# A change to a kernel

A Trainium2 kernel in raw Bass. Each change is traced through the code before it is run; then its result is given, and at the end why.

## The inputs

From the reference program:

~~~python
kernel_name = 'mk_adaln_ffn_d2_seqx_r8_c1b74d'
~~~

The reference program's inputs, by name, type and shape:

~~~text
x: float32 [16, 128, 128]
cond_256: float32 [16, 32]
L0_cond_Wqkv: float32 [384, 128]
L0_cond_bqkv: float32 [384]
L0_cond_Wout: float32 [128, 128]
L0_cond_bout: float32 [128]
L0_cond_Wc1: float32 [128, 160]
L0_cond_bc1: float32 [128]
L0_cond_Wc2: float32 [16, 128]
L0_cond_bc2: float32 [16]
L0_cond_We1: float32 [128, 32]
L0_cond_be1: float32 [128]
L0_cond_We2: float32 [128, 128]
L0_cond_be2: float32 [128]
L0_cond_ln_g: float32 [128]
L0_cond_ln_b: float32 [128]
L0_ffn_w_q: float32 [128, 2048]
L0_ffn_bn_gamma: float32 [2048]
L0_ffn_bn_beta: float32 [2048]
L0_ffn_keys: float32 [8, 32, 2, 128]
L0_ffn_down_embed: float32 [1024, 128]
L0_ffn_up_embed: float32 [1024, 128]
L1_cond_rms_w: float32 [128]
L1_cond_wg_W: float32 [128, 8]
L1_cond_wg_b: float32 [8]
L1_cond_gg_W: float32 [32, 8]
L1_cond_gg_b: float32 [8]
L1_cond_W1: float32 [8, 128, 256]
L1_cond_b1: float32 [8, 256]
L1_cond_W2: float32 [8, 256, 256]
L1_cond_b2: float32 [8, 256]
L1_cond_W3: float32 [8, 256, 128]
L1_cond_b3: float32 [8, 128]
L1_ffn_Wg: float32 [128, 8]
L1_ffn_W1: float32 [8, 128, 512]
L1_ffn_b1: float32 [8, 512]
L1_ffn_W2: float32 [8, 512, 128]
L1_ffn_b2: float32 [8, 128]
~~~

## The kernel

This version passes the check below. Parts that the changes do not touch are left out, as marked.

~~~python
from contextlib import ExitStack
import numpy as np
import concourse.bass as bass
from concourse import mybir
F32 = mybir.dt.float32
U32 = mybir.dt.uint32
ALU = mybir.AluOpType
ACT = mybir.ActivationFunctionType
AX_X = mybir.AxisListType.X
P = 128
B = 16
NH, HD = 16, 8
CD = 32
FG = 4
FIELD = 0.3 * 0.7
PH = 8
NK = 32
NE = 8
M1 = 256
FF = 512
# ... lines 21 to 27 stand in the diff
COLS_R = dict(bv=128, bc2=16, be2=128, ln_g=128, ln_b=128, wgb=8, ggb=8)
COLS_8 = dict(b3=128, b2f=128)
def columns(widths):
    at, n = {}, 0
    for name, w in widths.items():
# ... lines 33 to 42 stand in the diff
            "cov", "T0", "T1", "vareps0", "T2", "vareps1", "T3", "vareps2", "vareps3",
            "scale0", "ka0", "scale1", "ka1", "scale2", "ka2", "scale3", "ka3", "weff1", "sim_bias"]
def program(nc, xtok, xT, pA, pL, pC, pR, p8, wq, wqT, down, up, w1, w2, w3, f1, f2, out):
    A_AT, A_N = columns(COLS_A)
    L_AT, L_N = columns(COLS_L)
# ... lines 48 to 51 left out
    with ExitStack() as ctx:
        def sb(name, shape, dt=F32):
            return ctx.enter_context(nc.sbuf_tensor(name, shape, dt))
        def sem(name):
            return ctx.enter_context(nc.semaphore(name))
        x_all = sb("x_all", [P, B, P])
        x1T_all = sb("x1T_all", [P, TOK])
# ... lines 59 to 67 left out
        ident = sb("ident", [P, P])
        weff = sb("weff", [P, 512])
        sim_bias = sb("sim_bias", [P, 512])
        gate_bias = sb("gate_bias", [P, B, NE])
        iota8 = sb("iota8", [P, NE])
        mhalf = sb("mhalf", [P, B])
# ... lines 74 to 79 left out
        def part(n):
            used[0] += n
            assert used[0] <= 2 * RING * 1024
            return flat[:, used[0] - n:used[0]]
        wq_sb = part(2048)
        wqT_sb = part(2048)
# ... lines 86 to 92 stand in the diff
        cpack = part(C_N)
        rows = part(R_N)
        gate_rhs, gate_rows, ones = part(P), part(NE), part(P)
        hidb, fas = part(B), part(B)
        mx4 = part(16)
        tl, ec, cden, zden, rz_att = part(NH), part(NH), part(NH), part(NH), part(NH)
        o_n = part(P)
        v_stage = part(P)
        field_a, field_b, fpT, fa = part(P), part(P), part(B), part(P)
        small = part(32)
        o_sum, x1_sum = part(B), part(B)
# ... lines 104 to 110 stand in the diff
        def C(name):
            lo, hi = C_AT[name]
            return cpack[0:CD, lo:hi]
        def R(name, rows_=P):
            lo, hi = R_AT[name]
            return rows[0:rows_, lo:hi]
        S = [region[:, n, :] for n in range(RING)]
        E = [region[:, RING + n, :] for n in range(RING)]
# ... lines 119 to 124 left out
        dtop = sb("dtop", [P, PH, 8])
        etop = sb("etop", [P, PH, 8])
        zsum = sb("zsum", [P, PH])
        rz = [sb(f"rz{a}", [P, PH]) for a in range(2)]
        W_both = sb("W_both", [P, 2048])
# ... lines 130 to 137 stand in the diff
        x2T = sb("x2T", [P, 2 * P])
        square = sb("square", [P, P])
        ssq = sb("ssq", [P, 2])
        msq = sb("msq", [P, 2])
        rms = sb("rms", [P, 2])
# ... lines 143 to 160 left out
        banks = ctx.enter_context(nc.psum_tensor("banks", [P, 8, 512], F32))
        def bank(n, a=0, b=512):
            return banks[:, n, a:b]
        ld_a, ld_c, ld_r, ld_x0, ld_x, ld_wq, ld_wqT = (
            sem("ld_" + n) for n in ("a", "c", "r", "x0", "x", "wq", "wqT"))
        ld_w, ld_l = sem("ld_w"), sem("ld_l")
# ... lines 167 to 173 stand in the diff
        s_ec, s_cden = sem("s_ec"), sem("s_cden")
        s_S, s_mx, s_D, s_E, s_T, s_ET, s_pv = (sem("att_" + n) for n in ("S", "mx", "D", "E", "T", "ET", "pv"))
        s_zd, s_rz, s_on, s_os, s_ostore = sem("s_zd"), sem("s_rzatt"), sem("s_on"), sem("s_os"), sem("s_ostore")
        s_oTp, s_oT, s_x1p, s_x1 = sem("s_oTp"), sem("s_oT"), sem("s_x1p"), sem("s_x1")
        t_x1s, t_simp, t_simr, t_sim = sem("t_x1s"), sem("t_simp"), sem("t_simr"), sem("t_sim")
        topk = sem("topk")
        t_top, t_ez, t_zs, t_rz = (sem("t_" + n) for n in ("top", "ez", "zs", "rz"))
        t_Hp, t_G = sem("t_Hp"), sem("t_G")
        t_P, t_Tp, t_PT, t_x2p, t_x2, t_xst, t_ssq, t_trp, t_x2T = (
            sem("t_" + n) for n in ("P", "Tp", "PT", "x2p", "x2", "xst", "ssq", "trp", "x2T"))
        h_S, h_E, h_me, h_w = sem("h_S"), sem("h_E"), sem("h_me"), sem("h_w")
        e_h1, e_r1, e_h2, e_r2, e_hf, e_g = (sem("e_" + n) for n in ("h1", "r1", "h2", "r2", "hf", "g"))
        e_y, e_acc = sem("e_y"), sem("e_acc")
        g_msq, g_rms, g_g1p, g_lg, g_exp1, g_g2p, g_exp2 = (
            sem("g_" + n) for n in ("msq", "rms", "g1p", "lg", "exp1", "g2p", "exp2"))
        gate = sem("gate")
        g_cw, g_cwTp, g_cwT, g_bias, g_badd, g_cTp, g_cT = (
            sem("g_" + n) for n in ("cw", "cwTp", "cwT", "bias", "badd", "cTp", "cT"))
        tables = sem("tables")
        g_out = sem("g_out")
        def wait(eng, s, value):
            if not isinstance(value, int) or value > 0:
                eng.wait_ge(s, value)
        def col(ap, i):
            return ap[:, ds(i, 1)] if not isinstance(i, int) else ap[:, i:i + 1]
        def cols(ap, i, n=P):
            return ap[:, ds(i * n, n)] if not isinstance(i, int) else ap[:, i * n:(i + 1) * n]
# ... lines 201 to 206 left out
        def _(sp):
            sp.dma_start(apack, pA).then_inc(ld_a, 16)
            sp.dma_start(cpack[0:CD, :], pC).then_inc(ld_c, 16)
            sp.dma_start(x1T_all[:, 0:4 * P], xT[:, 0:4 * P]).then_inc(ld_x0, 16)
            sp.dma_start(rows, pR.broadcast_to([P, R_N])).then_inc(ld_r, 16)
            sp.dma_start(x1T_all[:, 4 * P:TOK], xT[:, 4 * P:TOK]).then_inc(ld_x, 16)
            sp.dma_start(lpack[:, :], pL).then_inc(ld_l, 16)
            sp.dma_start(ident[:, :], pA[:, A_AT["ident"][0]:A_AT["ident"][1]]).then_inc(ld_l, 16)
            sp.dma_start(epack[:, :], p8).then_inc(ld_l, 16)
            sp.dma_start(wq_sb, wq).then_inc(ld_wq, 16)
            sp.dma_start(wqT_sb, wqT).then_inc(ld_wqT, 16)
# ... lines 218 to 235 left out
            sp.wait_ge(g_out, 32 * NG)
        @block.gpsimd
        def _(pool):
            pool.memset(mhalf[:, :], -0.5).then_inc(pool_setup, 1)
            pool.memset(ones, 1.0).then_inc(pool_setup, 1)
# ... lines 241 to 255 stand in the diff
                pool.wait_ge(s_os, b + 1)
                pool.tensor_copy(cols(o_all, b), o_s).then_inc(s_ostore, 1)
            def stage_x(b):
                wait(pool, s_proj, b)
# ... lines 260 to 297 stand in the diff
                if h == 0:
                    pool.wait_ge(t_simr, t + 1)
                wait(pool, h_me, hs - RING + 1)
                pool.tensor_tensor(
                    S[h].rearrange("p (i j) -> p i j", i=NK),
                    sim[a][:, h, :].unsqueeze(2).broadcast_to([P, NK, NK]),
                    sim[a][:, PH + h, :].unsqueeze(1).broadcast_to([P, NK, NK]),
                    ALU.add).then_inc(h_S, 1)
            def weigh(t, a):
                pool.wait_ge(h_w, 8 * t + 8)
                pool.wait_ge(t_G, t + 1)
                pool.tensor_tensor(W[a], W[a], G[a], ALU.mult).then_inc(t_P, 1)
# ... lines 310 to 312 left out
            for c in range(4):
                pool.wait_ge(dve_norm, NORM_DVE.index(f"vareps{c}") + 1)
                pool.tensor_tensor(rstd[:, 4 * c:4 * c + 4], small[:, 4 * c:4 * c + 4], mhalf[:, 0:4],
                                   ALU.pow).then_inc(pool_norm, 1)
            def turn(g, peer, new, more=True):
# ... lines 318 to 324 left out
                if new:
                    keep_x2(t - 1, 1)
                    pool.wait_ge(g_msq, g)
                    pool.tensor_tensor(rms[:, :], msq[:, :], mhalf[:, 0:2], ALU.pow).then_inc(g_rms, 1)
# ... lines 329 to 348 left out
            turn(NG - 1, True, True, more=False)
            turn(NG, False, True, more=False)
        @block.tensor
        def _(pe):
            def mm(o, l, r, start=True, stop=True):
                return pe.matmul(o, l, r, start=start, stop=stop)
            pe.wait_ge(ld_a, 16)
            pe.wait_ge(ld_c, 16)
            pe.wait_ge(pool_setup, 4)
            mm(bank(7, 0, B), C("wc1c"), C("csT")).then_inc(pe_setup, 1)
            mm(bank(6, 0, B), C("we1T"), C("csT")).then_inc(pe_setup, 1)
# ... lines 360 to 470 stand in the diff
                mm(bank(2 + c), cov, U[:, 512 * c:512 * c + 512]).then_inc(pe_norm, 1)
            def variance(c):
                wait_norm(f"T{c}")
                for k in range(4):
                    m = mm(bank(2 + c, k, k + 1), T[:, P * (4 * c + k):P * (4 * c + k + 1)], ones[:, 0:1])
                m.then_inc(pe_norm, 1)
            def folded_keys(c):
                wait_norm(f"ka{c}")
                for k in range(4 * c, 4 * c + 4):
                    m = mm(bank(2 + c // 2, NK * (k % 8), NK * (k % 8) + NK), wqT_sb[:, P * k:P * k + P],
                           ka[:, NK * k:NK * k + NK])
# ... lines 482 to 484 left out
            mm(bank(7, 0, P), mean_bc, A("ident")).then_inc(pe_norm, 1)
            pe.wait_ge(s_x1, B)
            for t in range(B):
                if t % 4 == 0:
                    wait_norm(f"centred{t // 4}")
                m = mm(bank(6, 0, P), o_c[:, P * t:P * t + P], o_c[:, P * t:P * t + P],
# ... lines 491 to 496 stand in the diff
            cov_U(2)
            variance(1)
            cov_U(3)
            variance(2)
            mm(bank(7), ones, kb, start=True, stop=False)
# ... lines 502 to 507 left out
            mm(bank(7), x1neg, weff[:, :], start=False, stop=True).then_inc(pe_norm, 1)
            def key_scores(t, a):
# ... lines 510 to 512 left out
                mm(bank(6), x1s[a][:, :], weff[:, :]).then_inc(t_simp, 1)
            def expert_inputs(t, a, c):
# ... lines 515 to 517 left out
                mm(bank(c), x1s[a][:, :], downT[:, 512 * c:512 * c + 512]).then_inc(t_Hp, 1)
            def weights_T(t, a):
                pe.wait_ge(t_P, t + 1)
                if a == 1:
                    pe.wait_ge(t_G, min(t + 2, B) if isinstance(t, int) else t + 2)
# ... lines 523 to 526 left out
            def peer_out(t):
                pe.wait_ge(t_PT, t + 1)
                wait(pe, t_x2T, t)
                wait(pe, t_simr, min(t + 3, B) if isinstance(t, int) else t + 3)
# ... lines 531 to 533 left out
            def x2_T(t, a):
                pe.wait_ge(t_x2, t + 1)
                pe.transpose(bank(6, P, 2 * P), x2s[a][:, :], ident[:, :]).then_inc(t_trp, 1)
# ... lines 537 to 604 left out
            def turn(g, peer, new, old, more=True):
                t, G1, G2 = 2 * g, g - 1, g - 2
                for s in range(16):
# ... lines 608 to 659 left out
                    if s == 13 and more:
# ... lines 661 to 664 left out
                    if s == 14 and more:
# ... lines 666 to 670 left out
                turn(g, True, True, True)
            turn(NG - 1, True, True, True, more=False)
            turn(NG, False, True, True, more=False)
            turn(NG + 1, False, False, True, more=False)
        @block.scalar
# ... lines 676 to 699 stand in the diff
                act.activation(oT, bank(6, 144, 272), ACT.Copy, accum_out=col(o_sum, b)).then_inc(s_oT, 1)
            def out_x1(b):
                act.wait_ge(s_x1p, b + 1)
                act.activation(cols(x1T_all, b), bank(6, 144, 272), ACT.Identity, bias=A("bout"),
# ... lines 704 to 747 stand in the diff
                if h == 0:
                    act.wait_ge(t_top, t + 1)
                wait(act, h_w, hs - RING + 1)
                act.activation(E[h], S[h], ACT.Exp, bias=neg_max[a][:, h:h + 1]).then_inc(h_E, 1)
            def first_weights(t, a):
# ... lines 753 to 756 left out
                act.activation(W[a], E[0], ACT.Copy, scale=rz[a][:, 0:1]).then_inc(h_w, 1)
            def exp_top(t):
                act.wait_ge(t_top, t + 1)
                wait(act, t_zs, t)
                act.activation(etop[:, :, :], dtop[:, :, :], ACT.Exp).then_inc(t_ez, 1)
            def expert_inputs(t, a):
                act.wait_ge(t_Hp, 2 * t + 2)
                wait(act, t_P, t - 1)
                act.activation(G[a], banks[:, 0:2, :].rearrange("p c n -> p (c n)"),
                               ACT.Gelu_apprx_tanh).then_inc(t_G, 1)
            def weights_T(t):
                act.wait_ge(t_Tp, t + 1)
                wait(act, t_x2p, t)
                act.activation(PT[:, :], banks[:, 0:2, :].rearrange("p c n -> p (c n)"), ACT.Copy).then_inc(t_PT, 1)
            def load_table(function, n):
                wait(act, tables, n)
                act.activation(unused[:, :], ident[:, 0:1], function).then_inc(tables, 1)
# ... lines 774 to 777 left out
            def x2_T(t, a, Gn):
                act.wait_ge(t_trp, t + 1)
                wait(act, e_h1, 8 * Gn)
                act.activation(x2T[:, P * a:P * a + P], bank(6, P, 2 * P), ACT.Copy).then_inc(t_x2T, 1)
            def hidden2(Gn, e):
                act.wait_ge(e_h2, 8 * Gn + e + 1)
                wait(act, e_y, 16 * Gn + e - 1)
                for n in range(2):
                    m = act.activation(H2[e % 2][:, n, :], bank(3, 256 * n, 256 * n + 256), ACT.Relu,
                                       bias=L("b2", 2 * e + n, 2 * e + n + 1))
                m.then_inc(e_r2, 1)
            def sum_T(Gn):
                act.wait_ge(g_cTp, Gn + 1)
                wait(act, e_hf, 16 * Gn)
                act.activation(cT[:, :], bank(7, 0, 256), ACT.Copy).then_inc(g_cT, 1)
            def gate1_exp(Gn):
                act.wait_ge(g_lg, Gn + 1)
                act.activation(lexp[:, :, :], lg[:, :, :], ACT.Exp).then_inc(g_exp1, 1)
            def gate2_exp(Gn):
                act.wait_ge(g_g2p, Gn + 1)
                act.activation(lexp[:, :, :].rearrange("p a e -> p (a e)"), bank(7, 0, 16), ACT.Exp,
                               scale=-1.0).then_inc(g_exp2, 1)
            def hidden1(Gn, e):
                act.wait_ge(e_h1, 8 * Gn + e + 1)
                wait(act, e_h2, 8 * Gn + e - 1)
                for n in range(2):
                    m = act.activation(H1[e % 2][:, n, :], bank(2, 256 * n, 256 * n + 256), ACT.Relu,
                                       bias=L("b1", 2 * e + n, 2 * e + n + 1))
# ... lines 806 to 817 left out
            act.wait_ge(pe_norm, NORM_PE.index("var3") + 1)
            expert_inputs(0, 0)
            act.wait_ge(pe_norm, NORM_PE.index("weff0") + 1)
            act.activation(weff[:, 0:256], bank(2, 0, 256), ACT.Copy).then_inc(act_norm, 1)
# ... lines 822 to 827 left out
            def turn(g, peer, new, old, more=True):
                t, G1, G2 = 2 * g, g - 1, g - 2
                for s in range(16):
# ... lines 831 to 871 left out
                    if s == 14 and more:
# ... lines 873 to 877 left out
            turn(NG - 1, True, True, True, more=False)
            turn(NG, False, True, True, more=False)
            turn(NG + 1, False, False, True, more=False)
        @block.vector
        def _(v):
            def setup_done(name):
                v.wait_ge(dve_setup, DVE_SETUP.index(name) + 1)
# ... lines 885 to 903 stand in the diff
            v.bn_aggr(small[0:B, 6:8], small[0:B, 0:6]).then_inc(dve_setup, 1)
            setup_done("aggr")
            v.tensor_scalar(small[0:B, 8:9], small[0:B, 7:8], 1e-5, None, ALU.add).then_inc(dve_setup, 1)
            v.wait_ge(pool_setup, 5)
            v.tensor_scalar(field_b[0:B, :], field_a[0:B, :], small[0:B, 6:7], small[0:B, 9:10],
                            ALU.subtract, ALU.mult).then_inc(dve_setup, 1)
            setup_done("f3")
# ... lines 911 to 954 stand in the diff
                v.wait_ge(s_zd, b + 1)
                v.reciprocal(rz_att, zden).then_inc(s_rz, 1)
                v.wait_ge(s_rz, b + 1)
                v.tensor_tensor(o_n.rearrange("p (h d) -> p h d", d=HD), o9[:, :, 0:HD],
                                rz_att.unsqueeze(2).broadcast_to([P, NH, HD]), ALU.mult).then_inc(s_on, 1)
                v.wait_ge(s_on, b + 1)
                v.wait_ge(s_vs, b + 1)
                wait(v, s_oTp, b)
                wait(v, s_ostore, b)
# ... lines 964 to 970 stand in the diff
            attend(B - 1, False)
            def norm_done(name):
                v.wait_ge(dve_norm, NORM_DVE.index(name) + 1)
            v.wait_ge(s_oT, B)
            v.tensor_reduce(small[:, 16:17], o_sum, AX_X, ALU.add).then_inc(dve_norm, 1)
            norm_done("mean_col")
            v.tensor_scalar(mean_bc, ones, small[:, 16:17], 1.0 / TOK, ALU.mult, ALU.mult).then_inc(dve_norm, 1)
            v.wait_ge(s_ostore, B)
            v.wait_ge(pe_norm, NORM_PE.index("mean_row") + 1)
            for c in range(4):
                four = lambda ap: ap[:, 512 * c:512 * c + 512].rearrange("p (t n) -> p t n", t=4)
                v.tensor_tensor(four(o_c), four(o_all), bank(7, 0, P).unsqueeze(1).broadcast_to([P, 4, P]),
                                ALU.subtract).then_inc(dve_norm, 1)
            v.wait_ge(s_x1, B)
            v.tensor_reduce(small[:, 17:18], x1_sum, AX_X, ALU.add).then_inc(dve_norm, 1)
            norm_done("x1mean")
            v.tensor_scalar(x1neg, ones, small[:, 17:18], -1.0 / TOK, ALU.mult, ALU.mult).then_inc(dve_norm, 1)
            k3 = lambda ap: ap.rearrange("p (c k) -> p c k", k=NK)
            v.tensor_tensor(k3(kb), k3(A("keysT")), A("beta").unsqueeze(2).broadcast_to([P, 16, NK]), ALU.mult).then_inc(dve_norm, 1)
            v.wait_ge(ld_l, 48)
            v.tensor_scalar(L("wgr"), L("wgr"), L("rms"), None, ALU.mult).then_inc(dve_norm, 1)
            v.wait_ge(pe_norm, NORM_PE.index("cov") + 1)
            v.tensor_scalar(cov, bank(6, 0, P), 1.0 / TOK, None, ALU.mult).then_inc(dve_norm, 1)
            def products(c):
                v.wait_ge(pe_norm, NORM_PE.index(f"CU{c}") + 1)
                v.tensor_tensor(T[:, 512 * c:512 * c + 512], bank(2 + c), U[:, 512 * c:512 * c + 512],
                                ALU.mult).then_inc(dve_norm, 1)
            def variance(c):
                v.wait_ge(pe_norm, NORM_PE.index(f"var{c}") + 1)
                v.tensor_scalar(small[:, 4 * c:4 * c + 4], bank(2 + c, 0, 4), 1e-5, None, ALU.add).then_inc(dve_norm, 1)
            def scaled_keys(c):
                v.wait_ge(pool_norm, c + 1)
                v.tensor_tensor(scale_a[:, 4 * c:4 * c + 4], rstd[:, 4 * c:4 * c + 4], A("gamma", 4 * c, 4 * c + 4),
                                ALU.mult).then_inc(dve_norm, 1)
                norm_done(f"scale{c}")
                v.tensor_tensor(k3(ka[:, P * c:P * c + P]), k3(A("keysT", P * c, P * c + P)),
                                scale_a[:, 4 * c:4 * c + 4].unsqueeze(2).broadcast_to([P, 4, NK]), ALU.mult).then_inc(dve_norm, 1)
# ... lines 1008 to 1017 left out
            v.wait_ge(pe_norm, NORM_PE.index("weff1") + 1)
            v.tensor_copy(weff[:, 256:512], bank(3, 0, 256)).then_inc(dve_norm, 1)
            v.wait_ge(pe_norm, NORM_PE.index("sim_bias") + 1)
            v.tensor_copy(sim_bias[:, :], bank(7)).then_inc(dve_norm, 1)
            norm_done("sim_bias")
            def key_sums(t, a):
                v.wait_ge(t_simp, t + 1)
                wait(v, h_S, 8 * t - 8)
                v.tensor_tensor(sim[a][:, :, :].rearrange("p c k -> p (c k)"), bank(6), sim_bias[:, :],
                                ALU.add).then_inc(topk, 1)
# ... lines 1028 to 1033 left out
            def pair_sums():
                v.wait_ge(topk, 2)
                v.tensor_tensor(pairs[:, :, :, :],
                                top_keys[:, 0:PH, :].unsqueeze(3).broadcast_to([P, PH, 8, 8]),
                                top_keys[:, PH:16, :].unsqueeze(2).broadcast_to([P, PH, 8, 8]), ALU.add).then_inc(topk, 1)
            def top_pairs(t, a):
# ... lines 1040 to 1046 left out
                v.tensor_scalar(neg_max[a][:, :].unsqueeze(2), top[a][:, :, 0:1], -1.0, None, ALU.mult).then_inc(t_sim, 1)
# ... lines 1048 to 1050 left out
            def top_sums(t, a):
                v.wait_ge(t_ez, t + 1)
                v.tensor_reduce(zsum[:, :], etop[:, :, :], AX_X, ALU.add).then_inc(t_zs, 1)
                v.wait_ge(t_zs, t + 1)
                v.reciprocal(rz[a][:, :], zsum[:, :]).then_inc(t_rz, 1)
            def mask(t, a, h):
                hs = 8 * t + h
                v.wait_ge(h_E, hs + 1)
                v.scalar_tensor_tensor(E[h], S[h], top[a][:, h, 7:8], E[h], ALU.is_ge, ALU.mult).then_inc(h_me, 1)
            def add_weights(t, a, h):
                hs = 8 * t + h
                v.wait_ge(h_me, hs + 1)
                if h == 0:
                    v.wait_ge(t_rz, t + 1)
                    wait(v, t_Tp, t - 1)
                    v.tensor_scalar(W[a], E[h], rz[a][:, 0:1], None, ALU.mult).then_inc(h_w, 1)
                else:
                    v.wait_ge(h_w, hs)
                    v.scalar_tensor_tensor(W[a], E[h], rz[a][:, h:h + 1], W[a], ALU.mult, ALU.add).then_inc(h_w, 1)
            def add_peer(t, a):
# ... lines 1071 to 1074 left out
                v.tensor_tensor(x2s[a][:, :], bank(6, 0, P), tile_of(x_all, t), ALU.add).then_inc(t_x2, 1)
            def mean_square(Gn):
                v.wait_ge(t_ssq, 2 * Gn + 2)
                wait(v, g_rms, Gn)
                v.tensor_scalar(msq[:, :], ssq[:, :], 1.0 / P, 1e-6, ALU.mult, ALU.add).then_inc(g_msq, 1)
# ... lines 1080 to 1087 left out
            def logit_max():
                v.wait_ge(gate, 1)
                v.tensor_reduce(lmax[:, :], lg[:, :, :], AX_X, ALU.max).then_inc(gate, 1)
# ... lines 1091 to 1094 left out
            def exp_sum(Gn):
                v.wait_ge(g_exp1, Gn + 1)
                v.tensor_reduce(lsum[:, :], lexp[:, :, :], AX_X, ALU.add).then_inc(gate, 2)
# ... lines 1098 to 1265 left out
            turn(NG - 1, True, True, True, more=False)
            turn(NG, False, True, True, more=False)
            turn(NG + 1, False, False, True, more=False)
def kernel(**inputs):
    import numpy as _np
# ... lines 1271 to 1273 left out
    i = {k: _np.asarray(v) for k, v in inputs.items()}
    c0, f0, c1, f1 = (lambda n, p=p: i[p + n] for p in ("L0_cond_", "L0_ffn_", "L1_cond_", "L1_ffn_"))
    f32 = _np.float32
    def side(parts, widths):
        return _np.concatenate([_np.reshape(parts[n], (-1, w)) for n, w in widths.items()], axis=1)
    WT = c0("Wqkv").T
    bqkv = c0("bqkv")
    pos = _np.arange(P, dtype=f32)
    inv = _np.power(f32(10000.0), _np.repeat(_np.arange(0, P, 2, dtype=f32) / f32(P), 2))
# ... lines 1283 to 1289 stand in the diff
        keysT=f0("keys").transpose(3, 2, 0, 1)), COLS_A)
    pL = side(dict(
        b1=c1("b1").reshape(16, P).T, b2=c1("b2").reshape(16, P).T, bf=f1("b1").reshape(32, P).T,
        wgr=c1("wg_W"), rms=c1("rms_w"), wgf=f1("Wg")), COLS_L)
    pC = side(dict(wc1c=c0("Wc1")[:, P:].T, csT=i["cond_256"].T, we1T=c0("We1").T, ggW=c1("gg_W")), COLS_C)
    pR = side(dict(bv=bqkv[2 * P:], bc2=c0("bc2"), be2=c0("be2"), ln_g=c0("ln_g"), ln_b=c0("ln_b"),
                   wgb=c1("wg_b"), ggb=c1("gg_b")), COLS_R)
    p8 = side(dict(b3=c1("b3"), b2f=f1("b2")), COLS_8)
    x = i["x"]
    w_q = f0("w_q")
    arrays = dict(
        xtok=x, xT=x.reshape(TOK, P).T, pA=pA, pL=pL, pC=pC, pR=pR, p8=p8, wq=w_q,
        wqT=w_q.reshape(P, 16, P).transpose(2, 1, 0).reshape(P, 16 * P),
# ... lines 1303 to 1306 left out
    for name, a in arrays.items():
        a = _np.ascontiguousarray(a)
        maps[f"in_{name}"] = a
        args.append(nc.dram_tensor(f"in_{name}", a.shape, _mybir.dt.from_np(a.dtype), kind="ExternalInput").ap())
# ... lines 1311 to 1314 left out
~~~

## The check

Each version is built for the chip and then run in the instruction-level simulator with its race detector on. The run must end, and the outputs must be finite and agree with the reference within bounds. A version can fail by a data race, a semaphore race, a deadlock, NaN or inf, wrong values, a read of memory that it has not written, or a refusal by the build. The simulator fills memory that was never written with NaN and refuses most reads of bytes that still belong to an earlier tile. The race detector takes semaphore waits and drains, with what follows from them, as order. Queue order serves between TensorE's matmuls and transposes, except in the row-tile case below; on another engine it does not order a compute instruction's write after an earlier compute instruction's read, whatever the distance. It also counts as data races, when nothing orders them, two engines on one PSUM bank and 32-partition quadrant, reads included; two matmuls from different row tiles of one tiling mode into one bank and quadrant; and two Pool instructions in which different Q7 cores both read or both write the same 16 partitions, the cores being counted from each operand's start partition. A wait on an engine's compute instruction covers its earlier compute instructions. Most reads of SBUF or PSUM bytes last written under another tensor's name are refused, padding included.

## Change 1, to the kernel above

~~~diff
--- before.py
+++ after.py
@@ -21,7 +21,7 @@
 NG = B // 2
 TOK = B * P
 RING = 8
-COLS_A = dict(wqT=128, wkT=128, wvT=128, bq=1, bk=1, head_of=16, woT=128, wo=128, wc1T=128, wc2T=16,
+COLS_A = dict(wqT=128, wkT=128, wvT=128, bq=1, bk=1, head4=4, woT=128, wo=128, wc1T=128, wc2T=16,
               we2T=128, peT=128, ident=128, bout=1, bc1=1, be1=1, gamma=16, beta=16, keysT=512)
 COLS_L = dict(b1=16, b2=16, bf=32, wgr=8, rms=1, wgf=8)
 COLS_C = dict(wc1c=128, csT=16, we1T=128, ggW=8)
@@ -33,10 +33,10 @@
         at[name] = (n, n + w)
         n += w
     return at, n
-PE_SETUP = ["hid_bias", "field1", "gate_bias", "field2", "fpT", "U0", "field_scores", "U1", "faT", "U2", "U3"]
+PE_SETUP = ["hid_bias", "field1", "gate_bias", "field2", "fpT", "field_scores", "faT", "U0", "U1", "U2", "U3"]
 DVE_SETUP = ["consts", "gate_rhs", "hid_bias", "gate_rows", "gate_bias", "f2", "stats", "aggr", "vareps",
              "f3", "f4g", "f4b", "fpT", "field_max", "fa_recip", "fa", "faT"]
-ACT_SETUP = ["field1", "U0", "field_exp", "U1", "U2", "U3"]
+ACT_SETUP = ["field1", "field_exp", "U0", "U1", "U2", "U3"]
 NORM_PE = ["mean_row", "cov", "CU0", "CU1", "var0", "CU2", "var1", "CU3", "var2", "var3", "weff0", "weff1",
            "sim_bias"]
 NORM_DVE = ["mean_col", "mean_bc", "centred0", "centred1", "centred2", "centred3", "x1mean", "x1neg", "kb", "wgr",
@@ -86,7 +86,7 @@
         U = part(2048)
         o_all = part(TOK)
         qT, kT = part(P), part(P)
-        k_heads = part(2048)
+        k_heads, ka, kb = part(512), part(512), part(512)
         apack = part(A_N)
         v_aug = part(NH * 9)
         xTs, thT, o_s, oT = part(P), part(P), part(P), part(P)
@@ -104,7 +104,6 @@
         mean_bc, x1neg = part(P), part(P)
         cov = part(P)
         rstd, scale_a = part(B), part(B)
-        ka, kb = k_heads[:, 0:512], k_heads[:, 512:1024]
         def A(name, a=0, b=None):
             lo, hi = A_AT[name]
             return apack[:, lo + a:hi if b is None else lo + b]
@@ -130,8 +129,8 @@
         G_both = sb("G_both", [P, 2048])
         W = [W_both[:, 1024 * a:1024 * a + 1024] for a in range(2)]
         G = [G_both[:, 1024 * a:1024 * a + 1024] for a in range(2)]
-        D = [W_both[:, 512 * r:512 * r + 512] for r in range(FG)]
-        ET = [G_both[:, 512 * r:512 * r + 512] for r in range(FG)]
+        D = [W_both[:, 1024 * q:1024 * q + 1024] for q in range(2)]
+        ET = [G_both[:, 1024 * q:1024 * q + 1024] for q in range(2)]
         o_c, T = W_both[:, :], G_both[:, :]
         PT = sb("PT", [P, 1024])
         x2s = [sb(f"x2s{a}", [P, P]) for a in range(2)]
@@ -167,7 +166,7 @@
         pe_setup, dve_setup, act_setup, pool_setup = (sem(n + "_setup") for n in ("pe", "dve", "act", "pool"))
         pe_norm, dve_norm, pool_norm, act_norm = (sem(n + "_norm") for n in ("pe", "dve", "pool", "act"))
         s_x = sem("s_x")
-        s_qk, s_proj = sem("s_qk"), sem("s_proj")
+        s_proj = sem("s_proj")
         s_q, s_kh = sem("s_q"), sem("s_kh")
         s_vst, s_v, s_vs = sem("s_vst"), sem("s_v"), sem("s_vs")
         s_tanh, s_coh, s_tl = sem("s_tanh"), sem("s_coh"), sem("s_tl")
@@ -241,15 +240,10 @@
             pool.memset(v_aug, 1.0).then_inc(pool_setup, 1)
             pool.iota(iota8[:, :], [[1, NE]], base=0, channel_multiplier=0,
                       allow_small_or_imprecise_dtypes=True).then_inc(pool_setup, 1)
-            pool.wait_ge(ld_x0, 16)
-            pool.tensor_copy(xTs, cols(x1T_all, 0)).then_inc(s_x, 1)
-            pool.wait_ge(pool_setup, 4)
-            pool.wait_ge(dve_setup, DVE_SETUP.index("vareps") + 1)
-            pool.tensor_tensor(small[0:B, 9:10], small[0:B, 8:9], mhalf[0:B, 0:1], ALU.pow).then_inc(pool_setup, 1)
             heads = lambda ap: ap.rearrange("p (h d) -> p h d", h=NH)
             def values(b):
                 pool.wait_ge(s_vst, b + 1)
-                wait(pool, s_pv, FG * b)
+                wait(pool, s_pv, 2 * b)
                 wait(pool, s_vs, b)
                 pool.tensor_tensor(heads(v_aug)[:, :, 0:HD], heads(v_stage), heads(R("bv")), ALU.add).then_inc(s_v, 1)
             def keep_output(b):
@@ -260,38 +254,41 @@
                 pool.tensor_copy(xTs, cols(x1T_all, b)).then_inc(s_x, 1)
             def head_keys(b):
                 pool.wait_ge(s_q, b + 1)
-                for r in range(FG):
-                    wait(pool, s_S, FG * (b - 1) + r + 1)
-                    pool.tensor_tensor(k_heads[:, 512 * r:512 * r + 512].rearrange("p (g n) -> p g n", g=FG),
-                                       kT.unsqueeze(1).broadcast_to([P, FG, P]),
-                                       A("head_of", FG * r, FG * r + FG).unsqueeze(2).broadcast_to([P, FG, P]),
-                                       ALU.mult).then_inc(s_kh, 1)
+                wait(pool, s_S, FG * b)
+                pool.tensor_tensor(k_heads.rearrange("p (g n) -> p g n", g=FG),
+                                   kT.unsqueeze(1).broadcast_to([P, FG, P]),
+                                   A("head4").unsqueeze(2).broadcast_to([P, FG, P]), ALU.mult).then_inc(s_kh, 1)
             def stage_x1(t, a):
                 wait(pool, t_Hp, 2 * t - 2)
                 pool.tensor_copy(x1s[a][:, :], cols(x1T_all, t)).then_inc(t_x1s, 1)
-            pool.wait_ge(ld_x, 16)
-            pool.wait_ge(ld_r, 16)
+            pool.wait_ge(ld_x0, 16)
+            pool.tensor_copy(xTs, cols(x1T_all, 0)).then_inc(s_x, 1)
             pool.wait_ge(ld_a, 16)
             head_keys(0)
+            stage_x(1)
+            pool.wait_ge(pool_setup, 4)
+            pool.wait_ge(ld_r, 16)
             values(0)
-            stage_x(1)
+            pool.wait_ge(dve_setup, DVE_SETUP.index("vareps") + 1)
+            pool.tensor_tensor(small[0:B, 9:10], small[0:B, 8:9], mhalf[0:B, 0:1], ALU.pow).then_inc(pool_setup, 1)
             head_keys(1)
             stage_x(2)
-            def attend(b, more):
+            pool.wait_ge(ld_x, 16)
+            def attend(b, more, stage_more):
+                if more:
+                    head_keys(b + 2)
+                if stage_more:
+                    stage_x(b + 3)
                 values(b + 1)
-                head_keys(b + 2)
                 keep_output(b)
-                if more:
-                    stage_x(b + 3)
-            attend(0, True)
+            attend(0, True, True)
             with pool.Fori(1, B - 3) as b:
-                attend(b, True)
-            attend(B - 3, False)
+                attend(b, True, True)
+            attend(B - 3, True, False)
             pool.wait_ge(s_x1, 2)
             stage_x1(0, 0)
             stage_x1(1, 1)
-            values(B - 1)
-            keep_output(B - 2)
+            attend(B - 2, False, False)
             keep_output(B - 1)
             def pair_scores(t, a, h):
                 hs = 8 * t + h
@@ -360,111 +357,100 @@
             pe.wait_ge(dve_setup, DVE_SETUP.index("gate_rhs") + 1)
             mm(bank(5, 0, P), ones[0:CD, :], gate_rhs[0:CD, :]).then_inc(pe_setup, 1)
             pe.wait_ge(act_setup, 1)
-            mm(banks[0:B, 1, 0:P], thT[:, 0:B], A("we2T")).then_inc(pe_setup, 1)
+            mm(banks[0:B, 6, 0:P], thT[:, 0:B], A("we2T")).then_inc(pe_setup, 1)
             def project(b):
                 pe.wait_ge(s_x, b + 1)
-                wait(pe, s_q, b)
-                mm(bank(0, 0, P), A("wqT"), xTs)
-                mm(bank(0, P, 2 * P), A("wkT"), xTs).then_inc(s_qk, 1)
                 wait(pe, s_tanh, b)
-                mm(bank(7, 0, P), xTs, A("wvT"))
-                mm(bank(7, P, 2 * P), A("wc1T"), xTs).then_inc(s_proj, 1)
+                mm(bank(7, 0, P), A("wqT"), xTs)
+                mm(bank(7, P, 2 * P), A("wkT"), xTs)
+                mm(bank(7, 2 * P, 3 * P), xTs, A("wvT"))
+                mm(bank(7, 3 * P, 4 * P), A("wc1T"), xTs).then_inc(s_proj, 1)
             def coherence(b):
                 pe.wait_ge(s_tanh, b + 1)
                 wait(pe, s_tl, b)
-                mm(bank(1, 0, NH), thT, A("wc2T")).then_inc(s_coh, 1)
-            def scores(b, r):
+                mm(bank(6, 272, 272 + NH), thT, A("wc2T")).then_inc(s_coh, 1)
+            def scores(b):
                 pe.wait_ge(s_q, b + 1)
-                pe.wait_ge(s_kh, FG * b + r + 1)
-                wait(pe, s_ET, FG * (b - 1) + r + 1)
-                mm(bank(2 + r), qT, k_heads[:, 512 * r:512 * r + 512]).then_inc(s_S, 1)
-            def transposes(b, r):
-                pe.wait_ge(s_E, FG * b + r + 1)
-                for g in range(FG):
-                    m = pe.transpose(banks[:, 2 + r, P * g:P * g + P], D[r][:, P * g:P * g + P], A("ident"))
+                pe.wait_ge(s_kh, b + 1)
+                wait(pe, s_D, 2 * b)
+                for r in range(FG):
+                    mm(bank(2 + r), qT[CD * r:CD * r + CD, :], k_heads[CD * r:CD * r + CD, :]).then_inc(s_S, 1)
+            def transposes(b, q):
+                pe.wait_ge(s_E, 2 * b + q + 1)
+                wait(pe, s_ET, 2 * b + q)
+                for g in range(8):
+                    m = pe.transpose(bank(g // FG, P * (g % FG), P * (g % FG) + P), D[q][:, P * g:P * g + P], A("ident"))
                 m.then_inc(s_T, 1)
-            def values(b, r):
-                pe.wait_ge(s_ET, FG * b + r + 1)
-                for g in range(FG):
-                    h = FG * r + g
-                    m = mm(bank(6, 9 * h, 9 * h + 9), ET[r][:, P * g:P * g + P], v_aug[:, 9 * h:9 * h + 9])
+            def values(b, q):
+                pe.wait_ge(s_ET, 2 * b + q + 1)
+                for g in range(8):
+                    h = 8 * q + g
+                    m = mm(bank(6, 9 * h, 9 * h + 9), ET[q][:, P * g:P * g + P], v_aug[:, 9 * h:9 * h + 9])
                 m.then_inc(s_pv, 1)
             def out_T(b):
                 pe.wait_ge(s_os, b + 1)
+                pe.wait_ge(s_tl, min(b + 2, B) if isinstance(b, int) else b + 2)
                 pe.transpose(bank(6, 144, 272), o_s, A("ident")).then_inc(s_oTp, 1)
             def out_proj(b):
                 pe.wait_ge(s_oT, b + 1)
                 mm(bank(6, 144, 272), A("woT"), oT).then_inc(s_x1p, 1)
-            def out_query(c, to):
-                mm(bank(to), A("wo"), wq_sb[:, 512 * c:512 * c + 512]).then_inc(pe_setup, 1)
+            def out_query(c):
+                if c == 0:
+                    pe.wait_ge(ld_wq, 16)
+                    pe.wait_ge(s_D, 2 * B)
+                mm(bank(2 + c), A("wo"), wq_sb[:, 512 * c:512 * c + 512]).then_inc(pe_setup, 1)
             def first_inputs(c):
                 if c == 0:
                     pe.wait_ge(ld_w, 16 * 8)
                     pe.wait_ge(ld_l, 48)
                     pe.wait_ge(t_x1s, 1)
-                    pe.wait_ge(s_q, B)
-                else:
-                    pe.wait_ge(s_tl, B)
+                    pe.wait_ge(s_ET, 2 * B)
                 mm(bank(c), x1s[0][:, :], downT[:, 512 * c:512 * c + 512]).then_inc(t_Hp, 1)
             def attend(b, more, project_more, first=False):
                 transposes(b, 0)
-                transposes(b, 1)
-                if not more:
-                    first_inputs(0)
+                if more:
+                    scores(b + 1)
                 if not first:
                     out_T(b - 1)
-                transposes(b, 2)
-                if first:
-                    pe.wait_ge(s_tl, 1)
-                    out_query(2, 1)
-                transposes(b, 3)
-                if first:
-                    pe.wait_ge(s_q, 2)
-                    out_query(3, 0)
-                else:
+                transposes(b, 1)
+                if not first:
                     out_proj(b - 1)
-                if more:
-                    scores(b + 1, 0)
-                else:
-                    first_inputs(1)
+                if project_more:
+                    project(b + 2)
                 pe.wait_ge(s_v, b + 1)
+                pe.wait_ge(s_tl, b + 1)
                 wait(pe, s_x1, b)
                 mm(bank(6, 384, 512), ones, v_aug.rearrange("p (h d) -> p h d", d=9)[:, :, 0:HD]).then_inc(s_vs, 1)
-                for r in range(FG):
-                    values(b, r)
-                    if more and r < FG - 1:
-                        scores(b + 1, r + 1)
-                if first:
-                    pe.wait_ge(act_setup, len(ACT_SETUP))
+                values(b, 0)
                 if more:
                     coherence(b + 1)
-                if project_more:
-                    project(b + 2)
+                values(b, 1)
             pe.wait_ge(dve_setup, DVE_SETUP.index("hid_bias") + 1)
             project(0)
+            pe.wait_ge(dve_setup, DVE_SETUP.index("gate_bias") + 1)
+            scores(0)
+            project(1)
             pe.wait_ge(dve_setup, DVE_SETUP.index("f4b") + 1)
-            pe.transpose(bank(1, 0, B), field_b[0:B, :], A("ident")[0:B, 0:B]).then_inc(pe_setup, 1)
-            pe.wait_ge(ld_wq, 16)
-            out_query(0, 2)
+            pe.transpose(bank(6, 0, B), field_b[0:B, :], A("ident")[0:B, 0:B]).then_inc(pe_setup, 1)
             pe.wait_ge(dve_setup, DVE_SETUP.index("fpT") + 1)
             mm(banks[0:B, 6, 0:P], fpT, A("peT")).then_inc(pe_setup, 1)
-            out_query(1, 3)
             pe.wait_ge(dve_setup, DVE_SETUP.index("fa") + 1)
-            pe.transpose(bank(1, 0, B), fa[0:B, :], A("ident")[0:B, 0:B]).then_inc(pe_setup, 1)
-            for r in range(FG):
-                if r < 2:
-                    pe.wait_ge(act_setup, ACT_SETUP.index(f"U{r}") + 1)
-                scores(0, r)
-            pe.wait_ge(dve_setup, len(DVE_SETUP))
+            pe.transpose(bank(6, 0, B), fa[0:B, :], A("ident")[0:B, 0:B]).then_inc(pe_setup, 1)
+            pe.wait_ge(dve_setup, DVE_SETUP.index("faT") + 1)
             coherence(0)
-            project(1)
             attend(0, True, True, first=True)
             with pe.Fori(1, B - 2) as b:
                 attend(b, True, True)
             attend(B - 2, True, False)
             attend(B - 1, False, False)
+            out_query(0)
+            out_query(1)
             out_T(B - 1)
             out_proj(B - 1)
+            out_query(2)
+            out_query(3)
+            first_inputs(0)
+            first_inputs(1)
             def wait_norm(name):
                 pe.wait_ge(dve_norm, NORM_DVE.index(name) + 1)
             def cov_U(c):
@@ -491,6 +477,7 @@
                        start=(t == 0), stop=(t == B - 1))
             m.then_inc(pe_norm, 1)
             wait_norm("cov")
+            pe.wait_ge(act_setup, len(ACT_SETUP))
             cov_U(0)
             cov_U(1)
             variance(0)
@@ -676,24 +663,24 @@
         def _(act):
             act.wait_ge(pe_setup, 2)
             act.activation(thT[:, 0:B], bank(6, 0, B), ACT.Relu, bias=A("be1")).then_inc(act_setup, 1)
-            def projected(b):
-                act.wait_ge(s_qk, b + 1)
+            def queries_keys(b):
+                act.wait_ge(s_proj, b + 1)
                 wait(act, s_S, FG * b)
-                act.activation(qT, bank(0, 0, P), ACT.Identity, bias=A("bq"))
-                wait(act, s_kh, FG * b)
-                act.activation(kT, bank(0, P, 2 * P), ACT.Identity, bias=A("bk")).then_inc(s_q, 1)
-                act.wait_ge(s_proj, b + 1)
+                act.activation(qT, bank(7, 0, P), ACT.Identity, bias=A("bq"))
+                wait(act, s_kh, b)
+                act.activation(kT, bank(7, P, 2 * P), ACT.Identity, bias=A("bk")).then_inc(s_q, 1)
+            def values_context(b):
                 wait(act, s_v, b)
-                act.activation(v_stage, bank(7, 0, P), ACT.Copy).then_inc(s_vst, 1)
+                act.activation(v_stage, bank(7, 2 * P, 3 * P), ACT.Copy).then_inc(s_vst, 1)
                 wait(act, s_coh, b)
-                act.activation(thT, bank(7, P, 2 * P), ACT.Tanh, bias=col(hidb, b)).then_inc(s_tanh, 1)
-            def exps(b, r):
-                act.wait_ge(s_D, FG * b + r + 1)
-                act.activation(D[r], D[r], ACT.Exp, scale=float(HD) ** -0.5).then_inc(s_E, 1)
-            def probs_T(b, r):
-                act.wait_ge(s_T, FG * b + r + 1)
-                wait(act, s_pv, FG * (b - 1) + r + 1)
-                act.activation(ET[r], bank(2 + r), ACT.Copy).then_inc(s_ET, 1)
+                act.activation(thT, bank(7, 3 * P, 4 * P), ACT.Tanh, bias=col(hidb, b)).then_inc(s_tanh, 1)
+            def exps(b, q):
+                act.wait_ge(s_D, 2 * b + q + 1)
+                act.activation(D[q], D[q], ACT.Exp, scale=float(HD) ** -0.5).then_inc(s_E, 1)
+            def probs_T(b, q):
+                act.wait_ge(s_T, 2 * b + q + 1)
+                wait(act, s_pv, 2 * (b - 1) + q + 1)
+                act.activation(ET[q], banks[:, 0:2, :].rearrange("p c n -> p (c n)"), ACT.Copy).then_inc(s_ET, 1)
             def out_T(b):
                 act.wait_ge(s_oTp, b + 1)
                 wait(act, s_x1p, b)
@@ -704,44 +691,46 @@
                                accum_out=col(x1_sum, b)).then_inc(s_x1, 1)
             def out_query(c):
                 act.wait_ge(pe_setup, PE_SETUP.index(f"U{c}") + 1)
-                act.activation(U[:, 512 * c:512 * c + 512], bank((2, 3, 1, 0)[c]), ACT.Copy).then_inc(act_setup, 1)
+                act.activation(U[:, 512 * c:512 * c + 512], bank(2 + c), ACT.Copy).then_inc(act_setup, 1)
             def attend(b, more, project_more, first=False):
                 probs_T(b, 0)
+                if not first:
+                    out_T(b - 1)
                 probs_T(b, 1)
                 if not first:
-                    out_T(b - 1)
-                probs_T(b, 2)
-                probs_T(b, 3)
-                if first:
-                    out_query(2)
-                    out_query(3)
-                else:
                     out_x1(b - 1)
                 act.wait_ge(s_tl, b + 1)
                 wait(act, s_cden, b)
                 act.activation(ec, tl, ACT.Exp, scale=-1.0).then_inc(s_ec, 1)
+                if project_more:
+                    queries_keys(b + 2)
                 if more:
-                    for r in range(FG):
-                        exps(b + 1, r)
+                    exps(b + 1, 0)
+                    exps(b + 1, 1)
                 if project_more:
-                    projected(b + 2)
+                    values_context(b + 2)
+            act.wait_ge(dve_setup, DVE_SETUP.index("hid_bias") + 1)
             act.wait_ge(pe_setup, PE_SETUP.index("field2") + 1)
-            projected(0)
-            out_query(0)
+            queries_keys(0)
+            values_context(0)
+            queries_keys(1)
             act.wait_ge(dve_setup, DVE_SETUP.index("field_max") + 1)
             act.activation(field_a[0:B, :], banks[0:B, 6, 0:P], ACT.Exp, bias=small[0:B, 10:11],
                            accum_out=small[0:B, 11:12]).then_inc(act_setup, 1)
-            out_query(1)
-            for r in range(FG):
-                exps(0, r)
-            projected(1)
+            exps(0, 0)
+            exps(0, 1)
+            values_context(1)
             attend(0, True, True, first=True)
             with act.Fori(1, B - 2) as b:
                 attend(b, True, True)
             attend(B - 2, True, False)
             attend(B - 1, False, False)
+            out_query(0)
             out_T(B - 1)
+            out_query(1)
             out_x1(B - 1)
+            out_query(2)
+            out_query(3)
             def exp_pairs(t, a, h):
                 hs = 8 * t + h
                 act.wait_ge(h_S, hs + 1)
@@ -885,19 +874,19 @@
             v.memset(small, 0.0).then_inc(dve_setup, 1)
             v.wait_ge(ld_a, 16)
             v.wait_ge(ld_c, 16)
-            v.wait_ge(ld_r, 16)
             cs = C("csT").unsqueeze(2).broadcast_to([CD, B, NE])
             gg = C("ggW").unsqueeze(1).broadcast_to([CD, B, NE])
             v.tensor_tensor(gate_rhs[0:CD, :].rearrange("p (b o) -> p b o", b=B), cs, gg, ALU.mult).then_inc(dve_setup, 1)
             v.wait_ge(pe_setup, 1)
             v.tensor_scalar(hidb, bank(7, 0, B), A("bc1"), None, ALU.add).then_inc(dve_setup, 1)
+            v.wait_ge(ld_r, 16)
             v.tensor_tensor(gate_rows, R("wgb"), R("ggb"), ALU.add).then_inc(dve_setup, 1)
             setup_done("gate_rows")
             v.wait_ge(pe_setup, PE_SETUP.index("gate_bias") + 1)
             v.tensor_tensor(gate_bias[:, :, :], bank(5, 0, P).rearrange("p (b o) -> p b o", b=B),
                             gate_rows.unsqueeze(1).broadcast_to([P, B, NE]), ALU.add).then_inc(dve_setup, 1)
             v.wait_ge(pe_setup, PE_SETUP.index("field2") + 1)
-            v.tensor_tensor(field_a[0:B, :], banks[0:B, 1, 0:P], R("be2", B), ALU.add).then_inc(dve_setup, 1)
+            v.tensor_tensor(field_a[0:B, :], banks[0:B, 6, 0:P], R("be2", B), ALU.add).then_inc(dve_setup, 1)
             setup_done("f2")
             v.bn_stats(small[0:B, 0:6], field_a[0:B, :]).then_inc(dve_setup, 1)
             setup_done("stats")
@@ -911,44 +900,46 @@
             v.tensor_tensor(field_a[0:B, :], field_b[0:B, :], R("ln_g", B), ALU.mult).then_inc(dve_setup, 1)
             setup_done("f4g")
             v.tensor_tensor(field_b[0:B, :], field_a[0:B, :], R("ln_b", B), ALU.add).then_inc(dve_setup, 1)
-            v.wait_ge(pe_setup, PE_SETUP.index("fpT") + 1)
-            v.tensor_copy(fpT, bank(1, 0, B)).then_inc(dve_setup, 1)
-            v.wait_ge(pe_setup, PE_SETUP.index("field_scores") + 1)
-            v.tensor_reduce(small[0:B, 10:11], banks[0:B, 6, 0:P], AX_X, ALU.max, negate=True).then_inc(dve_setup, 1)
-            v.wait_ge(act_setup, ACT_SETUP.index("field_exp") + 1)
-            v.reciprocal(small[0:B, 12:13], small[0:B, 11:12]).then_inc(dve_setup, 1)
-            setup_done("fa_recip")
-            v.tensor_scalar(fa[0:B, :], field_a[0:B, :], small[0:B, 12:13], FIELD, ALU.mult, ALU.mult).then_inc(dve_setup, 1)
-            v.wait_ge(pe_setup, PE_SETUP.index("faT") + 1)
-            v.tensor_copy(fas, bank(1, 0, B)).then_inc(dve_setup, 1)
-            quarter = lambda ap: ap.rearrange("p (g n) -> p g n", g=FG)
-            def row_max(b, r):
-                v.wait_ge(s_S, FG * b + r + 1)
-                v.tensor_reduce(mx4[:, FG * r:FG * r + FG], quarter(bank(2 + r)), AX_X, ALU.max).then_inc(s_mx, 1)
-            def minus_max(b, r):
-                v.wait_ge(s_mx, FG * b + r + 1)
-                wait(v, s_T, FG * (b - 1) + r + 1)
-                v.tensor_tensor(quarter(D[r]), quarter(bank(2 + r)),
-                                mx4[:, FG * r:FG * r + FG].unsqueeze(2).broadcast_to([P, FG, P]),
+            groups = lambda ap: ap.rearrange("p (g n) -> p g n", g=8)
+            def row_max(b, q):
+                v.wait_ge(s_S, FG * b + FG)
+                v.tensor_reduce(mx4[:, 8 * q:8 * q + 8],
+                                groups(banks[:, 2 + 2 * q:4 + 2 * q, :].rearrange("p c n -> p (c n)")),
+                                AX_X, ALU.max).then_inc(s_mx, 1)
+            def minus_max(b, q):
+                v.wait_ge(s_mx, 2 * b + q + 1)
+                wait(v, s_T, 2 * (b - 1) + q + 1)
+                v.tensor_tensor(groups(D[q]), groups(banks[:, 2 + 2 * q:4 + 2 * q, :].rearrange("p c n -> p (c n)")),
+                                mx4[:, 8 * q:8 * q + 8].unsqueeze(2).broadcast_to([P, 8, P]),
                                 ALU.subtract).then_inc(s_D, 1)
             def shifted_scores(b):
                 row_max(b, 0)
                 row_max(b, 1)
                 minus_max(b, 0)
-                row_max(b, 2)
                 minus_max(b, 1)
-                row_max(b, 3)
-                minus_max(b, 2)
-                minus_max(b, 3)
+            row_max(0, 0)
+            v.wait_ge(pe_setup, PE_SETUP.index("fpT") + 1)
+            v.tensor_copy(fpT, bank(6, 0, B)).then_inc(dve_setup, 1)
+            minus_max(0, 0)
+            v.wait_ge(pe_setup, PE_SETUP.index("field_scores") + 1)
+            v.tensor_reduce(small[0:B, 10:11], banks[0:B, 6, 0:P], AX_X, ALU.max, negate=True).then_inc(dve_setup, 1)
+            row_max(0, 1)
+            v.wait_ge(act_setup, ACT_SETUP.index("field_exp") + 1)
+            v.reciprocal(small[0:B, 12:13], small[0:B, 11:12]).then_inc(dve_setup, 1)
+            setup_done("fa_recip")
+            v.tensor_scalar(fa[0:B, :], field_a[0:B, :], small[0:B, 12:13], FIELD, ALU.mult, ALU.mult).then_inc(dve_setup, 1)
+            minus_max(0, 1)
+            v.wait_ge(pe_setup, PE_SETUP.index("faT") + 1)
+            v.tensor_copy(fas, bank(6, 0, B)).then_inc(dve_setup, 1)
             def attend(b, more):
                 v.wait_ge(s_coh, b + 1)
                 wait(v, s_ec, b)
-                v.tensor_tensor(tl, bank(1, 0, NH), R("bc2"), ALU.add).then_inc(s_tl, 1)
+                v.tensor_tensor(tl, bank(6, 272, 272 + NH), R("bc2"), ALU.add).then_inc(s_tl, 1)
                 if more:
                     shifted_scores(b + 1)
                 v.wait_ge(s_ec, b + 1)
                 v.tensor_scalar(cden, ec, 1e-8 / (1 - FIELD), (1 + 1e-8) / (1 - FIELD), ALU.mult, ALU.add).then_inc(s_cden, 1)
-                v.wait_ge(s_pv, FG * b + FG)
+                v.wait_ge(s_pv, 2 * b + 2)
                 v.wait_ge(s_cden, b + 1)
                 o9 = bank(6, 0, 144).rearrange("p (h d) -> p h d", d=9)
                 v.tensor_tensor(zden.unsqueeze(2), o9[:, :, HD:HD + 1], cden.unsqueeze(2), ALU.mult).then_inc(s_zd, 1)
@@ -964,7 +955,6 @@
                 v.scalar_tensor_tensor(o_s, bank(6, 384, 512), col(fas, b), o_n, ALU.mult, ALU.add).then_inc(s_os, 1)
             v.wait_ge(pool_setup, 5)
             setup_done("faT")
-            shifted_scores(0)
             attend(0, True)
             with v.Fori(1, B - 1) as b:
                 attend(b, True)
@@ -1283,7 +1273,7 @@
     pe = _np.sin(pos[:, None] / inv[None, :]).astype(f32)
     pA = side(dict(
         wqT=WT[:, 0:P], wkT=WT[:, P:2 * P], wvT=WT[:, 2 * P:], bq=bqkv[0:P], bk=bqkv[P:2 * P],
-        head_of=_np.repeat(_np.eye(NH, dtype=f32), HD, axis=0),
+        head4=_np.tile(_np.repeat(_np.eye(FG, dtype=f32), HD, axis=0), (FG, 1)),
         woT=c0("Wout").T, wo=c0("Wout"), wc1T=c0("Wc1")[:, :P].T, wc2T=c0("Wc2").T, we2T=c0("We2").T,
         peT=pe.T, ident=_np.eye(P, dtype=f32), bout=c0("bout"), bc1=c0("bc1"), be1=c0("be1"),
         gamma=f0("bn_gamma").reshape(16, P).T, beta=f0("bn_beta").reshape(16, P).T,
~~~

### Trace

1. The hunks in order.
- `COLS_A` and host `pA`: `head_of` (16 columns) becomes `head4` (4 columns).
- `PE_SETUP`, `ACT_SETUP`: U0..U3 move to the end.
- `k_heads` shrinks to 512; `ka`, `kb` get their own parts.
- `D`, `ET`: two halves of 1024; `s_qk` goes.
- Pool: one `head_keys` instruction per batch, new setup order, new `attend`.
- PE: field2, fpT, faT and coherence move to bank 6; `project` fills bank 7; `scores` becomes four K=32 matmuls into banks 2..5; transposes go to banks 0, 1; `out_query` and `first_inputs` move after the loop; a wait is added before `cov_U`.
- ACT: `projected` is split; `exps`, `probs_T` count 2 per batch.
- DVE: `ld_r` wait moves; reductions span two banks; setup is interleaved.

2. Values of the scores. `head4[p, g]` is 1 when (p mod 32)//8 = g. Row tile r holds heads 4r..4r+3, so bank 2+r, block g, is head 4r+g. `D[q]` covers banks 2+2q and 3+2q, heads 8q..8q+7, matching `h = 8 * q + g`. `head4` has 4×32 = 128 rows. `lhsT` and `rhs` both start at partition 32r. The Trainium skill, "TensorE: Matmul & The Clock Gate", allows tile positions 0/32/64/96. Each row tile has its own bank. The maths agrees.

3. Row tiles across batches. Bank 2+r always takes tile r. Earlier users: bank 5 holds the K=32 `gate_rhs` matmul from row tile 0, and scores(0) writes it from tile 96. `pe.wait_ge(dve_setup, ... "gate_bias")` stands before scores(0), and DVE's read waited on that matmul. Closed. Bank 7 (`hid_bias`) is released by the `hid_bias` wait before `project(0)`.

4. Bank 6 in setup. field1 is read by ACT, and `act_setup` 1 gates field2. DVE reads it (f2) before f4b, which gates the fpT transpose. Each later write waits on the DVE step named: `fpT`, `fa` (behind field_exp through `fa_recip`), `faT` before coherence(0). The `bank(6, 0, B)` transposes are K=16 from row tile 0. Nothing overlaps.

5. Can setup deadlock? PE: project(0), scores(0) needs `s_q` 1 and `s_kh` 1; both arrive without DVE. project(1) needs `s_x` 2 (Pool `stage_x(1)` after `s_proj` 1) and `s_tanh` 1. ACT `queries_keys(1)` needs `s_proj` 2, `s_S` 4, `s_kh` 1. The fpT transpose needs f4b, so `pool_setup` 5, which Pool issues after values(0) (`s_vst` 1, `ld_r`) and `vareps`. DVE `row_max(0, 0)` needs `s_S` 4, already issued. Pool `head_keys(1)` needs `s_q` 2. `values_context(1)` needs `s_v` 1 and `s_coh` 1; coherence(0) follows faT, which needs field_exp, earlier on ACT. No cycle.

6. thT. field2 reads `thT[:, 0:B]`; ACT overwrites it in values_context(0) after `pe_setup` ≥ 4. Later tanh waits `s_coh` b. Closed.

7. Bank 7 in the loop. project(b) waits `s_tanh` b; that tanh is ACT's last read of batch b−1 and covers the earlier three. ACT reads after `s_proj` b+1, set on the last matmul. `qT` is rewritten after `s_S` 4b and `kT` after `s_kh` b. `k_heads` is rewritten after `s_S` 4b. Counts fit one increment per batch, four for `s_S`.

8. Banks 0, 1 and 2..5. transposes(b, q) waits `s_ET` 2b+q: (0,0) none, (0,1) 1, (15,1) 31, each the previous copy. scores(b) waits `s_D` 2b, both subtractions of batch b−1. `D[q]` is rewritten after `s_T` 2(b−1)+q+1; `ET[q]` after `s_pv` of the same count. `mx4` rewriting at row_max(b+1) follows `s_S`, behind `s_D` 2b+2. Ordered.

9. Bank 6 in the loop, one bank for four engines' worth of traffic. PE order in attend(b): out_T(b−1), out_proj(b−1), colsum, values(b,0), coherence(b+1), values(b,1). DVE reads: `tl(b)`, `zden`, `o_n`, `o_s`. ACT reads: oT(b−1), x1(b−1).
- out_T(b−1) waits `s_os` b and `s_tl` b+1, so DVE's o_s(b−1) and tl(b) are done.
- ACT oT then out_proj then ACT x1 are chained; colsum waits `s_x1` b.
- DVE zden(b) waits `s_pv` 2b+2, after values(b,1) and so after coherence(b+1). tl(b+1) comes later on DVE, after `s_os`'s instruction, when PE writes of attend(b) are finished.
- tl(0) follows coherence(0); PE's first bank 6 write in attend(0) waits `s_tl` 1.
- Does ACT's oT(b−1) meet a DVE read? tl(b) precedes out_T; zden(b) follows colsum, which follows x1. No.
- out_T(14) waits `s_tl` 16; out_T(15) min(17,16) = 16. In the loop b−1 ≤ 12.

10. Loop cycle at a middle trip, b = 5. PE transposes(5,0), scores(6) needs `s_q` 7 (ACT attend(4)), `s_kh` 7 (Pool head_keys(6) in attend(4), needs `s_S` 24), `s_D` 12. out_T(4) needs `s_tl` 6: DVE tl(5) needs `s_coh` 6 (PE attend(4)) and `s_ec` 5. project(7) needs `s_x` 8: stage_x(7) in Pool attend(4), needing `s_proj` 7. It needs `s_tanh` 7: values_context(6) at the end of ACT attend(4), needing `s_v` 6 and `s_coh` 6. `s_v` 6 is values(5) in Pool attend(4): needs `s_vst` 6 (ACT attend(3)), `s_pv` 10, `s_vs` 5 (PE attend(4)). Pool's head_keys(6) there needs `s_q` 7, from project(6), which precedes colsum(4); colsum(4) needs `s_v` 5 from Pool attend(3), `s_tl` 5 and `s_x1` 4. coherence(6) needs `s_tanh` 7, met. keep_output(4) needs `s_os` 5 and DVE waits `s_ostore` 4, earlier. No cycle.

11. Trip 0. project(2) needs `s_x` 3 (setup) and `s_tanh` 2 (setup end). `v_aug` write by values(0) follows `pool_setup` 4, covering its memset. `stage_x(4)` in attend(1) follows `ld_x`.

12. Tail. Pool attend(13) does head_keys(15), no stage; it then waits `s_x1` 2, long met; attend(14) does values(15). out_query(0) waits `ld_wq` and `s_D` 32, freeing banks 2..5. ACT order U0, oT, U1, x1, U2, U3 matches PE. first_inputs waits `s_ET` 32 for banks 0, 1. `cov_U` waits `act_setup` 6, covering U and banks 2..5. `o_c` overwrites `W_both` after `s_oT` 16, behind all transposes; `T` follows all values. `ka`, `kb` are freshly written before use. The body of `stage_x1`'s timing against `t_Hp` is unchanged, and ACT's `expert_inputs(0, 0)` waits `t_Hp` 2. `mean_row` into bank 7 follows `mean_bc`, behind `s_oT` 16, which covers the last tanh.

13. Moved `ld_r` wait: `hidb` uses `A("bc1")`, from `ld_a`. ACT's `hidb` bias now waits `hid_bias`. Space shrinks by 512 words plus 12.

14. Remaining doubt. out_query after scores(15) in banks 2..5 is ordered through `s_D` 32. Lines for the PEER stage are left out and untouched. Two-bank PSUM reads on DVE are allowed by the Trainium skill, "Advanced Engine Details and Errata".

15. Weighing. No cycle, count mismatch or unordered pair turned up. The riskiest new access is coherence(b+1) into bank 6 beside DVE's `tl` read and out_T; it is closed by `pe.wait_ge(s_tl, min(b + 2, B) ...)` and `v.wait_ge(s_pv, 2 * b + 2)`. A pass is expected, a race the likeliest alternative.

Verdict before the run: it passes the check (chance of passing: 66 in 100).

### Result

The version passed the check. It also gave the right result on a Trainium2 chip.

## Why change 1 passed

A near version failed with a data race:

~~~text
PsumBankConflict: PSUM bank conflict (core 0): PE WRITE(banks) and the earlier DVE READ(banks) both use PSUM bank 6, partitions 0-31, and nothing orders them: the earlier instruction is DVE instruction #22 and engine PE is only synchronized with DVE instructions through #21.
Prior Instruction I-3446 : DVE TensorTensor wait:S[s_coh]>=1 out=[dt.float32@region_set+13497:[[16384, 128], [1, 16]]] in=[dt.float32@banks_set+3344:[[4096, 128], [1, 16]], dt.float32@region_set+12769:[[16384, 128], [1, 16]]] op=AluOpType.add  update:S[s_tl]++1
[cut]
~~~

From that version to this one:

~~~diff
--- before.py
+++ after.py
@@ -365,5 +365,5 @@
                 mm(bank(7, P, 2 * P), A("wkT"), xTs)
                 mm(bank(7, 2 * P, 3 * P), xTs, A("wvT"))
-                mm(bank(7, 3 * P, 4 * P), xTs, A("wc1T")).then_inc(s_proj, 1)
+                mm(bank(7, 3 * P, 4 * P), A("wc1T"), xTs).then_inc(s_proj, 1)
             def coherence(b):
                 pe.wait_ge(s_tanh, b + 1)
@@ -419,4 +419,5 @@
                     project(b + 2)
                 pe.wait_ge(s_v, b + 1)
+                pe.wait_ge(s_tl, b + 1)
                 wait(pe, s_x1, b)
                 mm(bank(6, 384, 512), ones, v_aug.rearrange("p (h d) -> p h d", d=9)[:, :, 0:HD]).then_inc(s_vs, 1)
~~~

Bank 6 is the place most at risk. The change moves coherence there, so DVE now reads `bank(6, 272, 272 + NH)` for `tl` while PE writes other columns of that bank. The deciding rule, stated by the check and by the Trainium skill, "PSUM — Partial Sum Buffer", is that two engines must not use one bank and quadrant with nothing to order them, even on disjoint columns.

For b ≥ 1, out_T(b−1) waits `s_tl` b+1 and so covers `tl(b)`. At b = 0, `first=True` skips out_T. PE's first bank 6 write in attend(0) is then `mm(bank(6, 384, 512), ones, ...)`, and `wait(pe, s_x1, b)` emits nothing for 0. The earlier waits of that trip on `s_E`, `s_D`, `s_ET`, `s_tanh` and `s_v` lead back to DVE work issued before `tl(0)`. Only `pe.wait_ge(s_tl, b + 1)` orders the pair.

The near version lacks that line. It also has the two operands of the `wc1T` matmul swapped, which changes what lands in bank 7 but no wait and no access to bank 6. Its message names I-3446, the DVE add that waits `s_coh` ≥ 1 and increments `s_tl`, which is `tl(0)`. The PE write is cut from the message. By the code, DVE instruction #21 is the `faT` copy that coherence(0) waits on, #22 is `tl(0)`, and that matmul is PE's next write to bank 6. The same skill page says such a collision on trn2 raises `PSUM_COLLISION` and can give the reader wrong data; no chip run of the near version is shown.

The trace in hindsight. The forecast was right. Step 9 decided it, with "PE's first bank 6 write in attend(0) waits `s_tl` 1", exactly the pair the near version broke. Step 15 named the coherence access but cited the out_T and `s_pv` waits, not `pe.wait_ge(s_tl, b + 1)`. Step 9's "four engines' worth" is false: three engines touch bank 6. Step 5's "both arrive without DVE" is false: project(0) and ACT's `queries_keys(0)` both stand behind the `hid_bias` wait on `dve_setup`, though that DVE step needs nothing from either, so there is still no cycle. Step 12's "matches PE" is false as to order: PE issues U0, U1, out_T, out_proj, while ACT reads U0, oT, U1, x1; the two orders differ without blocking each other. Step 13's "shrinks by 512 words" is right: 2048 becomes 3×512 = 1536, plus 12 from `head4`. Steps 12 and 14 rested partly on left-out PEER lines; the simulator pass and the correct chip result settle those doubts for this run.

To carry over. When a change moves a PE output into a PSUM bank that another engine reads, check each PE write to that bank on the peeled first trip as well, where `first=True` may skip the instruction whose wait protects later trips.
